# A change to a kernel

A Trainium2 kernel in Tile for eight cores. Each change is traced through the code before it is run; then its result is given, and at the end why.

## The reference

~~~python
import numpy as np
import jax
import jax.numpy as jnp
def _softmax(x, axis=-1):
    return jax.nn.softmax(x, axis=axis)
def _gelu(x):
    return jax.nn.gelu(x, approximate=True)
def _silu(x):
    return jax.nn.silu(x)
def _sigmoid(x):
    return jax.nn.sigmoid(x)
def _layernorm(x, axis=-1, eps=1e-05):
    m = jnp.mean(x, axis=axis, keepdims=True)
    v = jnp.var(x, axis=axis, keepdims=True)
    return (x - m) / jnp.sqrt(v + eps)
def _scatter_add(tgt, idx, src, axis=0):
    return tgt.at[idx].add(src)
def _segment_sum(src, seg, n):
    return jax.ops.segment_sum(src, seg, n)
kernel_name = 'mk_metaformer_d1_conv_nchw384_r2_16ce35'
def setup_float32(seed: int=0):
    np.random.seed(seed)
    _w = jnp.asarray
    def _rec_inputs():
        import jax
        import jax.numpy as jnp
        _gk = jax.random.key(0)
        x = -0.0001538 + 1 * jax.random.normal(jax.random.fold_in(_gk, 1), (16, 192, 32, 32), jnp.float32)
        return x
    x = _rec_inputs()
    def _L0_conv_setup():
        import jax, jax.numpy as jnp
        import numpy as np
        NUM_HEADS = 8
        EPS = 1e-12
        def _l2norm(t):
            n = jnp.sqrt(jnp.sum(t * t, axis=-1, keepdims=True))
            return t / jnp.maximum(n, EPS)
        key = jax.random.key(0)
        ks = jax.random.split(key, 4)
        B, C, H, W = (16, 192, 32, 32)
        x = jax.random.normal(ks[0], (B, C, H, W), dtype=jnp.float32)
        temperature = jnp.ones((NUM_HEADS, 1, 1), dtype=jnp.float32)
        qkv_w = jax.random.normal(ks[1], (3 * C, C), dtype=jnp.float32) * (1.0 / np.sqrt(C))
        qkv_b = jnp.zeros((3 * C,), dtype=jnp.float32)
        proj_w = jax.random.normal(ks[2], (C, C), dtype=jnp.float32) * (1.0 / np.sqrt(C))
        proj_b = jnp.zeros((C,), dtype=jnp.float32)
        return {'x': x, 'temperature': temperature, 'qkv_w': qkv_w, 'qkv_b': qkv_b, 'proj_w': proj_w, 'proj_b': proj_b}
    _L0_conv_all = _L0_conv_setup()
    _L0_conv_in = {k: v for k, v in _L0_conv_all.items() if k in ('temperature', 'qkv_w', 'qkv_b', 'proj_w', 'proj_b')}
    del _L0_conv_all
    def _L0_ffn_setup():
        import jax, jax.numpy as jnp
        import numpy as np
        NUM_EXPERTS = 4
        TOP_K = 2
        DIM = 192
        HID = 4 * DIM
        key = jax.random.key(0)
        ks = jax.random.split(key, 5)
        B, S = (16, 1024)
        scale_in = 1.0 / np.sqrt(DIM)
        scale_hid = 1.0 / np.sqrt(HID)
        return {'x': jax.random.normal(ks[0], (B, S, DIM), dtype=jnp.float32), 'gate_w': jax.random.normal(ks[1], (DIM, NUM_EXPERTS), dtype=jnp.float32) * scale_in, 'gate_b': jnp.zeros((NUM_EXPERTS,), dtype=jnp.float32), 'w1': jax.random.normal(ks[2], (NUM_EXPERTS, DIM, HID), dtype=jnp.float32) * scale_in, 'b1': jnp.zeros((NUM_EXPERTS, HID), dtype=jnp.float32), 'w2': jax.random.normal(ks[3], (NUM_EXPERTS, HID, DIM), dtype=jnp.float32) * scale_hid, 'b2': jnp.zeros((NUM_EXPERTS, DIM), dtype=jnp.float32)}
    _L0_ffn_all = _L0_ffn_setup()
    _L0_ffn_in = {k: v for k, v in _L0_ffn_all.items() if k in ('gate_w', 'gate_b', 'w1', 'b1', 'w2', 'b2')}
    del _L0_ffn_all
    return {'x': x, 'L0_conv_temperature': _L0_conv_in['temperature'], 'L0_conv_qkv_w': _L0_conv_in['qkv_w'], 'L0_conv_qkv_b': _L0_conv_in['qkv_b'], 'L0_conv_proj_w': _L0_conv_in['proj_w'], 'L0_conv_proj_b': _L0_conv_in['proj_b'], 'L0_ffn_gate_w': _L0_ffn_in['gate_w'], 'L0_ffn_gate_b': _L0_ffn_in['gate_b'], 'L0_ffn_w1': _L0_ffn_in['w1'], 'L0_ffn_b1': _L0_ffn_in['b1'], 'L0_ffn_w2': _L0_ffn_in['w2'], 'L0_ffn_b2': _L0_ffn_in['b2']}
def reference_float32(x, L0_conv_temperature, L0_conv_qkv_w, L0_conv_qkv_b, L0_conv_proj_w, L0_conv_proj_b, L0_ffn_gate_w, L0_ffn_gate_b, L0_ffn_w1, L0_ffn_b1, L0_ffn_w2, L0_ffn_b2):
    import jax
    import jax.numpy as jnp
    def _L0_conv_ref(x, temperature, qkv_w, qkv_b, proj_w, proj_b):
        import jax, jax.numpy as jnp
        import numpy as np
        NUM_HEADS = 8
        EPS = 1e-12
        def _l2norm(t):
            n = jnp.sqrt(jnp.sum(t * t, axis=-1, keepdims=True))
            return t / jnp.maximum(n, EPS)
        B, C, H, W = x.shape
        nH = NUM_HEADS
        hd = C // nH
        N = H * W
        x_flat = x.reshape(B, C, N).transpose(0, 2, 1)
        qkv = x_flat @ qkv_w.T + qkv_b
        qkv = qkv.reshape(B, N, 3, nH, hd).transpose(2, 0, 3, 1, 4)
        q, k, v = (qkv[0], qkv[1], qkv[2])
        q = _l2norm(q)
        k = _l2norm(k)
        attn = jnp.einsum('bhnd,bhmd->bhnm', q, k) * temperature
        attn = jax.nn.softmax(attn, axis=-1)
        out = jnp.einsum('bhnm,bhmd->bhnd', attn, v)
        out = out.transpose(0, 2, 1, 3).reshape(B, N, C)
        out = out @ proj_w.T + proj_b
        return out.transpose(0, 2, 1).reshape(B, C, H, W)
    def _L0_ffn_ref(x, gate_w, gate_b, w1, b1, w2, b2):
        import jax, jax.numpy as jnp
        import numpy as np
        NUM_EXPERTS = 4
        TOP_K = 2
        DIM = 192
        HID = 4 * DIM
        scores = jnp.einsum('bsd,de->bse', x, gate_w) + gate_b
        probs = jax.nn.softmax(scores, axis=-1)
        topk_vals, topk_idx = jax.lax.top_k(probs, TOP_K)
        mask = jnp.sum(jax.nn.one_hot(topk_idx, NUM_EXPERTS, dtype=probs.dtype), axis=-2)
        masked = probs * mask
        masked = masked / (jnp.sum(masked, axis=-1, keepdims=True) + 1e-09)
        h = jax.nn.gelu(jnp.einsum('bsd,edh->ebsh', x, w1) + b1[:, None, None, :], approximate=False)
        y = jnp.einsum('ebsh,ehd->ebsd', h, w2) + b2[:, None, None, :]
        out = jnp.einsum('bse,ebsd->bsd', masked, y)
        return out
    def _gn(v, G=32, eps=1e-05):
        B_, C_, H_, W_ = v.shape
        g = v.reshape(B_, G, C_ // G, H_, W_)
        m = jnp.mean(g, axis=(2, 3, 4), keepdims=True)
        s = jnp.var(g, axis=(2, 3, 4), keepdims=True)
        return ((g - m) / jnp.sqrt(s + eps)).reshape(v.shape)
    def _ln_c(v, eps=1e-06):
        m = jnp.mean(v, axis=1, keepdims=True)
        s = jnp.var(v, axis=1, keepdims=True)
        return (v - m) / jnp.sqrt(s + eps)
    def _ln_t(v, eps=1e-05):
        m = jnp.mean(v, axis=-1, keepdims=True)
        s = jnp.var(v, axis=-1, keepdims=True)
        return (v - m) / jnp.sqrt(s + eps)
    def _to_tokens(v):
        B_, C_, H_, W_ = v.shape
        return v.reshape(B_, C_, H_ * W_).transpose(0, 2, 1)
    def _from_tokens(t, like):
        B_, C_, H_, W_ = like.shape
        return t.transpose(0, 2, 1).reshape(B_, C_, H_, W_)
    x = x + _L0_conv_ref(_ln_c(x), L0_conv_temperature, L0_conv_qkv_w, L0_conv_qkv_b, L0_conv_proj_w, L0_conv_proj_b)
    t = _to_tokens(x)
    t = t + _L0_ffn_ref(_ln_t(t), L0_ffn_gate_w, L0_ffn_gate_b, L0_ffn_w1, L0_ffn_b1, L0_ffn_w2, L0_ffn_b2)
    x = _from_tokens(t, x)
    return x
_drawn_inputs = setup_float32
def setup_float32(seed=0):
    import zlib
    import numpy as np
    out = dict(_drawn_inputs(seed))
    spreads = {'L0_conv_temperature': (1.0, 0.2),
     'L0_conv_qkv_b': (0.0, 0.1),
     'L0_conv_proj_b': (0.0, 0.1),
     'L0_ffn_gate_b': (0.0, 0.1),
     'L0_ffn_b1': (0.0, 0.1),
     'L0_ffn_b2': (0.0, 0.1)}
    factors = {}
    for name, (base, spread) in spreads.items():
        noise = np.random.default_rng([zlib.crc32(name.encode()), seed]).standard_normal(out[name].shape)
        drawn = base * np.exp(spread * noise) if base else spread * noise
        out[name] = jnp.asarray(drawn.astype(out[name].dtype))
    for name, factor in factors.items():
        out[name] = (out[name] * factor).astype(out[name].dtype)
    return out
def setup_inputs():
    return {k: jnp.asarray(v).astype(jnp.bfloat16) for k, v in setup_float32(0).items()}
def reference(**inputs):
    out = reference_float32(**{k: v.astype(jnp.float32) for k, v in inputs.items()})
    return jax.tree.map(lambda v: v.astype(jnp.bfloat16), out)
~~~

## The kernel

This version passes the check below. Parts that the changes do not touch are left out, as marked.

~~~python
import math
from concourse import bass, mybir
from concourse.masks import make_identity
BF = mybir.dt.bfloat16
F32 = mybir.dt.float32
I32 = mybir.dt.int32
ACT = mybir.ActivationFunctionType
OP = mybir.AluOpType
AX = mybir.AxisListType
ET = mybir.EngineType
def input_shard_spec():
    return {"x": (("core_a", "core_b", "hbm"), None, None, None)}
def kernel(tc, ins, outs):
    nc = tc.nc
    out = outs[0]
    x = ins["x"]
    p = "L0_conv_"
    f = "L0_ffn_"
    PE, DVE, SC, POOL, SP = nc.tensor, nc.vector, nc.scalar, nc.gpsimd, nc.sync
    with (
        tc.sbuf_pool(name="const", bufs=1) as cp,
        tc.sbuf_pool(name="work", bufs=2) as wk,
# ... lines 23 to 28 left out
    ):
        SC.preload_act_table(ACT.Abs_reciprocal_sqrt)
        xs = [cp.tile([96, 2, 1024], BF, name=f"x{b}") for b in range(2)]
        xv = [x[b].rearrange("(t p) h w -> p t (h w)", p=96) for b in range(2)]
        wq = cp.tile([96, 6, 192], BF, name="wq")
# ... lines 34 to 38 left out
        braw = cp.tile([128, 2], BF, name="braw")
        DVE.memset(braw[:], 0.0)
        traw = cp.tile([128, 1], BF, name="traw")
# ... lines 42 to 48 left out
        temp1 = cp.tile([128, 8], BF, name="temp1")
# ... lines 50 to 53 left out
        qkvb = cp.tile([128, 384], BF, name="qkvb")
        SP.dma_start(out=qkvb[:], in_=ins[p + "qkv_b"][0:384].unsqueeze(0).broadcast_to([128, 384]))
        SP.dma_start(out=xs[1][:], in_=xv[1])
        wp = cp.tile([96, 2, 192], BF, name="wp")
        SP.dma_start(out=wp[:], in_=ins[p + "proj_w"].rearrange("(t p) c -> p t c", p=96))
        ident = cp.tile([128, 128], BF, name="ident")
        wTp = cp.tile([96, 2, 2, 4, 32], BF, name="wTp")
        blk = cp.tile([128, 128], BF, name="blk")
        ones = cp.tile([96, 96], BF, name="ones")
        eps6 = cp.tile([96, 1], F32, name="eps6")
# ... lines 64 to 73 left out
        def mis(shape, dt, name):
            if state["bank"] == "s":
                return ps_s.tile(shape, dt, name=name, tag="s")
            state["f2"] = None
            return ps_m.tile(shape, dt, name=name, tag="m")
        def rsqrt(dst, src, shape, tag):
            y0 = sm.tile(shape, F32, name="y0", tag=tag + "y0", bufs=1)
            a = sm.tile(shape, F32, name="ra", tag=tag + "ra", bufs=1)
            y1 = sm.tile(shape, F32, name="y1", tag=tag + "y1", bufs=1)
            def guess():
                DVE.tensor_scalar(y0[:].bitcast(I32), src.bitcast(I32), -0.5, float(0x5F3759DF), OP.mult, OP.add)
            def it(cur, nxt):
                DVE.scalar_tensor_tensor(a[:], cur, -0.5, cur, OP.mult, OP.mult)
                DVE.tensor_tensor(a[:], a[:], src, OP.mult)
                DVE.scalar_tensor_tensor(nxt, a[:], 1.5, cur, OP.add, OP.mult)
            return [lambda: (guess(), it(y0[:], y1[:])), lambda: it(y1[:], dst)]
        warm = cp.tile([128, 512], BF, name="warm")
        DVE.memset(warm[:], 0.0)
        wps = ps_o.tile([128, 512], F32, name="wps", tag="o")
        for i in range(8):
            PE.matmul(wps[:], warm[:, 0:128], warm[:], start=i == 0, stop=i == 7)
        def busy(n):
            for _ in range(n):
                PE.matmul(wps[:], warm[:, 0:128], warm[:], start=True, stop=True)
        wsum = sm.tile([96, 6], F32, name="wsum", bufs=1)
        wmean = sm.tile([96, 6], F32, name="wmean", bufs=1)
        wc = cp.tile([96, 6, 192], BF, name="wc")
        wT = cp.tile([96, 2, 576], BF, name="wT")
        def centre(ts, t0, n):
            DVE.tensor_reduce(wsum[:, t0 : t0 + n], wq[:, t0 : t0 + n, :], AX.X, OP.add)
            DVE.tensor_scalar(wmean[:, t0 : t0 + n], wsum[:, t0 : t0 + n], 1.0 / 192, None, OP.mult)
            for t in ts:
                DVE.tensor_scalar(wc[:, t, :], wq[:, t, :], wmean[:, t : t + 1], None, OP.subtract)
        centre((0, 2), 0, 4)
        psA = ps_m.tile([96, 2, 2, 96], BF, name="psA", tag="m")
        for cc in range(2):
            for i, t in enumerate((0, 2)):
                PE.transpose(psA[:, cc, i, :], wc[:, t, cc * 96 : (cc + 1) * 96], ident[0:96, 0:96])
        xsq = cp.tile([96, 2, 1024], BF, name="xsq0", tag="hT1")
        xn = cp.tile([96, 2, 1024], BF, name="xn", tag="hT0")
# ... lines 114 to 116 left out
        for cc in range(2):
# ... lines 118 to 120 left out
        for hf in range(2):
            sl = slice(hf * 512, hf * 512 + 512)
            s = ps_s.tile([96, 2, 512], F32, name="lnps", tag="s")
# ... lines 124 to 128 left out
        m2 = [wk.tile([96, 512], F32, name="m2", tag="uqb") for _ in range(2)]
        var = [wk.tile([96, 512], F32, name="var", tag="urn") for _ in range(2)]
        rstd0 = [wk.tile([96, 512], BF, name="rstd0", tag="osb") for _ in range(2)]
        m24 = cp.tile([128, 1], F32, name="m24")
        DVE.tensor_reduce(m24[:], id24, AX.XY, OP.add)
        tv = cp.tile([128, 1], F32, name="tv")
        DVE.tensor_copy(tv[:], traw[:])
        bv2 = cp.tile([128, 2], F32, name="bv2")
        DVE.tensor_copy(bv2[:], braw[:])
        na = cp.tile([128, 1], F32, name="na")
        DVE.scalar_tensor_tensor(na[:], tv[:], -1.0, tv[:], OP.mult, OP.min)
        tm = cp.tile([128, 1], F32, name="tm")
        DVE.tensor_scalar(tm[:], tv[:], -1.0, 1.0, OP.mult, OP.add)
        bqo = cp.tile([128, 1], F32, name="bqo")
        bsq = cp.tile([128, 2], F32, name="bsq")
        tq = cp.tile([128, 1], F32, name="tq")
# ... lines 145 to 147 left out
        tempf = cp.tile([128, 8], F32, name="tempf")
        DVE.tensor_copy(tempf[:], temp1[:])
        tabs = cp.tile([128, 8], F32, name="tabs")
        DVE.scalar_tensor_tensor(tabs[:], tempf[:], -1.0, tempf[:], OP.mult, OP.max)
        tneg = cp.tile([128, 8], F32, name="tneg")
        DVE.tensor_scalar(tneg[:], tabs[:], -1.0, None, OP.mult)
        tflag = cp.tile([1, 2], F32, name="tflag")
        DVE.tensor_reduce(tflag[:, 0:1], tabs[0:1, :], AX.X, OP.max)
        tflagi = cp.tile([1, 1], I32, name="tflagi")
# ... lines 157 to 164 left out
        m24n = cp.tile([128, 1], F32, name="m24n")
# ... lines 166 to 180 left out
        qkT = [cp.tile([128, 4, 1024], BF, name=f"qkT{b}") for b in range(2)]
        def unit_a(w, hf):
            sl = slice(hf * 512, hf * 512 + 512)
            s = ps_s.tile([128, 2, 512], F32, name="un", tag="s")
# ... lines 185 to 192 left out
            sq = wk.tile([128, 512], BF, name="usq", tag="usq")
            SC.activation(sq[:], s[:, 0, :], ACT.Square, bias=bsq[:, w : w + 1])
            qb = wk.tile([128, 512], F32, name="uqb", tag="uqb")
# ... lines 196 to 200 left out
        def unit_b(w, hf, u):
            s, sq, qb = u
            sl = slice(hf * 512, hf * 512 + 512)
            PE.matmul(s[:, 1, :], blk[:], sq[:], start=True, stop=True)
            rn = wk.tile([128, 512], F32, name="urn", tag="urn")
            SC.activation(rn[:], s[:, 1, :], ACT.Abs_reciprocal_sqrt)
            DVE.scalar_tensor_tensor(qkT[0][:, 2 * w, sl], rn[:], 1e12, qb[:], OP.min, OP.mult)
        def wt_prep(ts, dst):
            ps = ps_m.tile([96, 2, 2, 96], BF, name="wps", tag="m")
            for cc in range(2):
                for i, t in enumerate(ts):
                    PE.transpose(ps[:, cc, i, :], wc[:, t, cc * 96 : (cc + 1) * 96], ident[0:96, 0:96])
            for cc in range(2):
                DVE.tensor_copy(dst(cc), ps[:, cc, :, :])
# ... lines 215 to 230 left out
        va = [cp.tile([128, 8, 8, 32], BF, name=f"va{b}") for b in range(2)]
# ... lines 232 to 234 left out
        qkn = cp.tile([128, 8, 4, 4, 32], BF, name="qkn")
        POOL.memset(qkn[:, :, :, :, 24:32], 0.0)
        POOL.memset(qkn[:, :, 2:4, :, 24:25], 1.0)
        sel4 = cp.tile([128, 4], BF, name="sel4")
        POOL.tensor_copy(sel4[:].unsqueeze(2), id24)
        gwa = cp.tile([128, 4], BF, name="gwa")
        gwb = cp.tile([128, 4], BF, name="gwb")
        gwr = cp.tile([128, 4], BF, name="gwr")
# ... lines 243 to 246 left out
        w1x = cp.tile([128, 3, 4, 3, 128], BF, name="w1x")
        wrow = cp.tile([128, 4, 768], BF, name="wrow", tag="every0")
# ... lines 249 to 262 left out
        pb = cp.tile([128, 192], BF, name="pb")
        POOL.memset(pb[:], 0.0)
        SP.dma_start(out=pb[24:25, :], in_=ins[p + "proj_b"][:].unsqueeze(0))
        bv = cp.tile([128, 2, 128], BF, name="bv")
# ... lines 267 to 273 left out
        w2 = cp.tile([128, 4, 6, 192], BF, name="w2")
        for e in range(4):
            SP.dma_start(out=w2[:, e, :, :], in_=ins[f + "w2"][e].rearrange("(k p) c -> p k c", p=128))
        b2b = cp.tile([16, 4, 192], BF, name="b2b")
# ... lines 278 to 280 left out
        aT = [cp.tile([128, 2, 512], BF, name=f"aT{k}") for k in range(2)]
        yt = cp.tile([128, 4, 384], BF, name="yt")
        POOL.memset(yt[:, :, 319:320], 1.0)
        POOL.memset(yt[:, :, 383:384], 1.0)
        yT = [cp.tile([128, 3, 512], BF, name="yT0")]
        x1 = [cp.tile([128, 4, 192], F32, name=f"x1_{k}", tag=f"x1_{k % 3}") for k in range(4)]
        hT = {}
        gat = [cp.tile([128, 4, 4], F32, name=f"gat{k}") for k in range(4)]
        pw = cp.tile([128, 2, 192], BF, name="pw")
        gws = {}
        def prep_wt(ts, g):
            def go():
                for t in ts:
                    if t % 2:
                        DVE.tensor_scalar(wc[:, t, :], wq[:, t, :], wmean[:, t : t + 1], None, OP.subtract)
                ps = mis([96, 2, 2, 96], BF, "wps")
                for cc in range(2):
                    for i, t in enumerate(ts):
                        PE.transpose(ps[:, cc, i, :], wc[:, t, cc * 96 : (cc + 1) * 96], ident[0:96, 0:96])
                for cc in range(2):
                    dst = wT[:, cc, 0:384].rearrange("p (w g o) -> p w g o", w=2, g=2)[:, :, g, :]
                    DVE.tensor_copy(dst, ps[:, cc, :, :])
            return go
        def prep_offsets():
            for t in range(8):
                POOL.tensor_copy(qkn[:, t, 0:2, :, 24], tneg[:].rearrange("p (g h) -> p g h", g=2))
        def prep_proj():
            wpp = cp.tile([96, 2, 8, 32], BF, name="wpp")
# ... lines 309 to 319 left out
        def prep_bias():
            ps = mis([128, 192], F32, "wps")
            for g in range(2):
                PE.matmul(ps[:], bv[:, g, :], pw[:, g, :], start=g == 0, stop=g == 1)
            t = sm.tile([128, 192], F32, name="pbt", bufs=1)
            DVE.tensor_tensor(t[:], ps[:], pb[:], OP.add)
            DVE.tensor_tensor(pw[:, 0, :], pw[:, 0, :], t[:], OP.add)
        def prep_w1(e, u, i, eng):
            wr = wrow[:, e, :].rearrange("p (j u q) -> p u j q", u=2, q=128)
            sl = slice(64 * u, 64 * u + (63 if i == 2 else 64))
            eng.tensor_tensor(w1x[sl, i, e, :, :], w1x[sl, i, e, :, :], wr[sl, u, :, :], OP.subtract)
        def prep_gates():
            ga = sm.tile([128, 4], F32, name="ga", bufs=1)
            DVE.tensor_tensor(ga[:], gwa[:], gwr[:], OP.subtract)
            hi = cp.tile([128, 4], BF, name="gahi")
            DVE.tensor_copy(hi[:], ga[:])
            lo = cp.tile([128, 4], BF, name="galo")
            DVE.tensor_tensor(lo[:], ga[:], hi[:], OP.subtract)
            gb = sm.tile([64, 4], F32, name="gb", bufs=1)
            DVE.tensor_tensor(gb[:], gwb[0:64, :], gwr[0:64, :], OP.subtract)
            bb = cp.tile([128, 4], BF, name="gbb")
            DVE.memset(bb[:], 0.0)
            DVE.tensor_copy(bb[0:64, :], gb[:])
            gl = cp.tile([64, 4], BF, name="gblo")
# ... lines 344 to 346 left out
            zr = cp.tile([1, 4], BF, name="gbz")
# ... lines 348 to 350 left out
        class Qk:
            def __init__(self, b):
                self.b = b
                self.qk = cp.tile([128, 8, 4, 96], BF, name=f"qk{b}", tag="qk")
                self.n2 = cp.tile([128, 4, 8, 4], F32, name=f"n2{b}", tag="n2")
                self.rn = cp.tile([128, 4, 8, 4], F32, name=f"rn{b}", tag="rn")
                self.rstd = cp.tile([128, 8], F32, name=f"rstd{b}", tag="rstd")
                self.red = []
            def square(self):
                self.x2 = cp.tile([96, 2, 1024], BF, name=f"xsq{self.b}", tag="hT1")
                for h in range(2):
                    sl = slice(h * 512, (h + 1) * 512)
                    POOL.tensor_tensor(self.x2[:, :, sl], xs[1][:, :, sl], xs[1][:, :, sl], OP.mult)
            def stats(self):
                ps = mis([128, 8, 4], F32, "stps")
                for t in range(8):
                    sl = slice(t * 128, (t + 1) * 128)
                    for cc in range(2):
                        PE.matmul(ps[:, t, 0:2], xs[1][:, cc, sl], ones[:, 0:2], start=cc == 0, stop=cc == 1)
                    for cc in range(2):
                        PE.matmul(ps[:, t, 2:4], self.x2[:, cc, sl], ones[:, 0:2], start=cc == 0, stop=cc == 1)
                self.st = sm.tile([128, 8, 4], F32, name="stsb", bufs=1)
                DVE.tensor_copy(self.st[:], ps[:])
            def stats_items(self):
                v2 = sm.tile([128, 8], F32, name="v2")
                def go():
                    mu = sm.tile([128, 8], F32, name="mu", bufs=1)
                    DVE.tensor_scalar(mu[:], self.st[:, :, 0], 1.0 / 192, None, OP.mult)
                    mu2 = sm.tile([128, 8], F32, name="mu2", bufs=1)
                    DVE.tensor_tensor(mu2[:], mu[:], mu[:], OP.mult)
                    vr = sm.tile([128, 8], F32, name="vr", bufs=1)
                    DVE.scalar_tensor_tensor(vr[:], self.st[:, :, 2], 1.0 / 192, mu2[:], OP.mult, OP.subtract)
                    DVE.tensor_scalar(v2[:], vr[:], 0.0, 1e-6, OP.max, OP.add)
                return [go] + rsqrt(self.rstd[:], v2[:], [128, 8], "st")
            def part(self, ts, runs, gs):
# ... lines 386 to 402 left out
                for j, t in enumerate(ts):
# ... lines 404 to 410 left out
                    sqt = wk.tile([128, n, 96], BF, name="sqt", tag="sqt", bufs=4)
                    DVE.tensor_tensor(sqt[:], dst, dst, OP.mult)
                    self.red.append((t, gs, sqt))
            def reduce(self, left=0):
                while len(self.red) > left:
                    t, gs, sqt = self.red.pop(0)
                    DVE.tensor_reduce(
                        self.n2[:, gs, t, :], sqt[:].rearrange("p g (h d) -> p g h d", d=24), AX.X, OP.add
                    )
            def norm_items(self, gs):
                n = len(range(4)[gs])
                nn = sm.tile([128, n, 8, 4], F32, name="nn", tag=f"nn{n}", bufs=1)
                rs = self.rs = sm.tile([128, n, 8, 4], F32, name="rs", tag=f"rs{n}", bufs=1)
                def floor():
                    self.reduce()
                    DVE.tensor_scalar(nn[:], self.n2[:, gs, :, :], 1e-24, None, OP.max)
                def fin():
                    for i, g in enumerate(range(4)[gs]):
                        if g < 2:
                            tb = tempf[:, 4 * g : 4 * g + 4].unsqueeze(1).broadcast_to([128, 8, 4])
                            DVE.tensor_tensor(rs[:, i, :, :], rs[:, i, :, :], tb, OP.mult)
                return [floor] + rsqrt(rs[:], nn[:], [128, n, 8, 4], f"nr{n}") + [fin]
            def scale(self, t, gs, eng):
                for i, g in enumerate(range(4)[gs]):
                    eng.tensor_tensor(
                        qkn[:, t, g, :, 0:24],
                        self.qk[:, t, g, :].rearrange("p (h d) -> p h d", d=24),
                        self.rs[:, i, t, :].unsqueeze(2).broadcast_to([128, 4, 24]),
                        OP.mult,
                    )
            def trans(self, j, gs):
                n = len(range(4)[gs])
                ps = mis([128, n, 512], BF, "tps")
                for i, g in enumerate(range(4)[gs]):
                    for t in range(4):
                        PE.transpose(
                            ps[:, i, t * 128 : (t + 1) * 128],
                            qkn[:, j * 4 + t, g, :, :].rearrange("p h d -> p (h d)"),
                            ident[:],
                        )
                DVE.tensor_copy(qkT[self.b][:, gs, j * 512 : (j + 1) * 512], ps[:])
# ... lines 452 to 470 left out
                    def go(ts=tuple(range(t, t + per))):
                        self.part(ts, runs, gs)
                        self.reduce(2)
# ... lines 474 to 488 left out
        mx = cp.tile([128, 8, 8], F32, name="mx")
        mxb = cp.tile([128, 8, 8], BF, name="mxb")
        def fallback(b, gs, nts):
            with tc.If(flag != 0):
                for g in gs:
                    for hh in range(4):
                        h = 4 * g + hh
                        r = slice(32 * hh, 32 * hh + 24)
                        for nt in nts:
                            ps = ps_s.tile([128, 2, 512], F32, name="mps", tag="s")
                            for m in range(2):
                                PE.matmul(
                                    ps[:, m, :],
                                    qkT[b][r, g, nt * 128 : (nt + 1) * 128],
                                    qkT[b][r, 2 + g, m * 512 : (m + 1) * 512],
                                    start=True,
                                    stop=True,
                                )
                            DVE.tensor_reduce(mx[:, h, nt : nt + 1], ps[:], AX.XY, OP.max)
                            DVE.tensor_scalar(mxb[:, h, nt : nt + 1], mx[:, h, nt : nt + 1], -1.0, None, OP.mult)
                for g in gs:
                    for nt in nts:
                        sl = slice(nt * 128, (nt + 1) * 128)
                        em = wk.tile([128, 4, 32], BF, name="emx", tag="usq")
                        DVE.memset(em[:], 0.0)
                        DVE.tensor_copy(em[:, :, 24], mxb[:, 4 * g : 4 * g + 4, nt])
                        ps = ps_s.tile([128, 128], F32, name="eps", tag="s")
                        PE.matmul(ps[:], em[:].rearrange("p h d -> p (h d)"), ident[:], start=True, stop=True)
                        DVE.scalar_tensor_tensor(
                            qkT[b][:, g, sl], qkT[b][:, g, sl], m24n[:, 0:1], ps[:], OP.mult, OP.add
                        )
        back, pend, now_seq = [], [], [0]
        qs = {key: [] for key in ("v0", "prep", "tr", "norm", "proj", "gate", "stat", "part", "v", "ffn2")}
        end = {key: 0.0 for key in qs}
        fs = {"T": 0.0, "D": 0.0, "cols": 0, "tol": 0.2}
        KEEP = (800, 800)
        def dve(us):
            us *= 1.0 if now_seq[0] < 4 else 0.8
            fs["D"] = max(fs["D"], fs["T"]) + us
            return fs["D"]
        def head(key):
            lst = qs[key]
            return lst[0] if lst and end[key] + lst[0][1] <= fs["T"] + fs["tol"] else None
        def run(key):
            c, gap, fn, us = qs[key].pop(0)
            if us:
                end[key] = dve(us)
            fn()
        def free_items(ahead=1.0):
            for key in qs:
                while head(key) and head(key)[0] == 0 and (fs["D"] - fs["T"] < ahead or head(key)[3] == 0):
                    run(key)
        def pick(keys=None):
            for key in keys or qs:
                it = head(key)
                if it and it[0]:
                    fs["cols"] += it[0]
                    run(key)
                    return True
            return False
        def slot(two=False, base=0.9, least=1.9, keys=None):
            fs["cols"] = 0
            if back:
                back.pop(0)()
            pick(keys)
            if two:
                state["bank"] = "s"
                pick()
                state["bank"] = "m"
            free_items(1.6 if now_seq[0] < 4 else 2.8)
            fs["T"] += max(least, base + fs["cols"] / 1700)
        def keep(dst):
            while fs["cols"] < KEEP[now_seq[0] < 4]:
                n = min(512, KEEP[now_seq[0] < 4] - fs["cols"])
                PE.matmul(dst[:, 0:n], warm[:, 0:128], warm[:, 0:n], start=True, stop=True, skip_group_check=True)
                fs["cols"] += n
        def burn(n):
            ps = ps_s.tile([128, 512], F32, name="dps", tag="s")
            for _ in range(n):
                PE.matmul(ps[:], warm[:, 0:128], warm[:], start=True, stop=True, skip_group_check=True)
        banks_all = ["m", "s", "s", "s"]
        def wide(n=1, keys=None):
            for _ in range(n):
                banks_all.append(banks_all.pop(0))
                state["bank"] = banks_all[-1]
                fs["cols"] = 0
                if now_seq[0] > 3:
                    fs["tol"] = 0.1
                    free_items(2.0)
                if not pick(keys):
                    fs["T"] += 0.3
                state["bank"] = "m"
                if now_seq[0] < 4:
                    free_items(2.0)
                else:
                    fs["tol"] = 0.9
                fs["T"] += fs["cols"] / 1700
        def left(keys):
            return [it for key in keys for it in qs[key] if it[0]]
        def finish(keys):
            while any(qs[key] for key in keys):
                wide(1, keys)
        def pv(st, mt, pts):
            blk, b, g, o, done = st
            n = blk[2] * 128
            w = 4 // blk[2]
            for u in range(w):
                for h in range(4):
                    PE.matmul(
                        o[32 * h : 32 * h + 32, 0:n],
                        va[b][:, mt + u, g * 4 + h, :],
                        pts[h // 2][:, h % 2, u * n : u * n + n],
                        start=mt + u == 0,
                        stop=mt + u == 7,
                        skip_group_check=True,
                    )
            if mt + w == 8:
                osb = wk.tile([128, 512], BF, name="osb", tag="osb")
                DVE.tensor_copy(osb[:, 0:n], o[:, 0:n])
                done(osb)
        def flush(n=1):
            while pend and n:
                pv(*pend.pop(0))
                n -= 1
        def quad(b, blk, g, mt, st):
# ... lines 614 to 616 left out
            tiles = [ps_s.tile([128, 2, 512], F32, name="s", tag="s") for _ in range(2)]
            keep(tiles[0][:, 0, :])
            for u in range(4 // nt):
                for j in range(2):
                    for hp in (1, 0):
                        r = slice(32 * (2 * hp + j), 32 * (2 * hp + j) + 25)
                        PE.matmul(
                            tiles[hp][:, j, u * n : u * n + n],
                            qkT[b][r, 2 + g, (mt + u) * 128 : (mt + u + 1) * 128],
                            qkT[b][r, g, q0 : q0 + n],
                            start=True,
                            stop=True,
                            skip_group_check=True,
                        )
            pts = []
            for hp in range(2):
                pt = pp.tile([128, 2, 512], BF, name="pt", tag="pt")
                SC.activation(pt[:], tiles[hp][:], ACT.Exp)
                pts.append(pt)
            two = len(left(("norm", "proj", "gate", "ffn2"))) > 2 and now_seq[0] >= 4
            if state["due"]:
                two = len(left(state["set"])) + state["more"] > state["due"]
                state["due"] -= 1
            if len(pend) >= 2:
                flush()
            if mt == 0:
                st[3] = ps_o.tile([128, 512], F32, name="o", tag="o")
            pend.append((st, mt, pts))
            slot(two)
        def norm_items(blk, g, osb):
            s_, t0, nt = blk
            n, c0 = nt * 128, t0 * 128
            cell = {}
            def den():
                ps = mis([128, 4 * nt], F32, "dnps")
                for nt_ in range(nt):
                    PE.matmul(
                        ps[:, nt_ * 4 : nt_ * 4 + 4],
                        osb[:, nt_ * 128 : (nt_ + 1) * 128],
                        sel4[:],
                        start=True,
                        stop=True,
                    )
                r = sm.tile([128, 16], F32, name="rden", bufs=2)
                DVE.reciprocal(r[:, 0 : 4 * nt], ps[:])
                rb = cell["r"] = wk.tile([128, 16, 32], BF, name="rdenb", tag="rdenb")
                DVE.tensor_copy(
                    rb[:, 0 : 4 * nt, :], r[:, 0 : 4 * nt].unsqueeze(2).broadcast_to([128, 4 * nt, 32])
                )
            def mul():
                ps = mis([128, n], F32, "bcps")
                for t in range(nt):
                    PE.matmul(
                        ps[:, t * 128 : (t + 1) * 128],
                        cell["r"][:, t * 4 : t * 4 + 4, :].rearrange("p h d -> p (h d)"),
                        ident[:],
                        start=True,
                        stop=True,
                    )
                DVE.tensor_tensor(aT[s_ % 2][:, g, c0 : c0 + n], osb[:, 0:n], ps[:], OP.mult)
            return [(100, 0.1, den, 0.55), (128 * nt, 0.1, mul, 0.15 * nt)]
        def proj_items(blk):
# ... lines 679 to 681 left out
            mv = cp.tile([128, nt, 2], F32, name=f"mv{id_}", tag=f"mv{nt}")
            rs = cp.tile([128, nt], F32, name=f"rsn{id_}", tag=f"rsn{nt}")
            a, y, xr = aT[s_ % 2], yt, x1[s_]
            def proj(t):
                ps = mis([128, 2, 192], F32, "pps")
                for j in range(2):
# ... lines 688 to 690 left out
                    for g in range(2):
                        PE.matmul(
                            ps[:, j, :], a[:, g, sl], pw[:, g, :], start=g == 0, stop=False, skip_group_check=True
                        )
                    for cc in range(2):
                        PE.matmul(
                            ps[:, j, cc * 96 : (cc + 1) * 96],
                            xs[b][:, cc, xl],
                            ident[0:96, 0:96],
                            start=False,
                            stop=cc == 1,
                            skip_group_check=True,
                        )
                DVE.tensor_copy(xr[:, t0 + t : t0 + t + 2, :], ps[:])
                for j in range(2):
                    st = sm.tile([128, 6], F32, name="st")
                    DVE.bn_stats(st[:], ps[:, j, :])
                    DVE.bn_aggr(mv[:, t + j, :], st[:])
            ve = sm.tile([128, nt], F32, name="ve", tag=f"ve{nt}")
            def var_eps():
                DVE.tensor_scalar(ve[:], mv[:, :, 1], 1e-5, None, OP.add)
            def norm(t):
                for c0, d0, n in ((0, 0, 128), (128, 256, 63)):
                    DVE.tensor_scalar(
                        y[:, t0 + t, d0 : d0 + n],
                        xr[:, t0 + t, c0 : c0 + n],
                        mv[:, t, 0:1],
                        rs[:, t : t + 1],
                        OP.subtract,
                        OP.mult,
                    )
            def dup(t):
                t2 = slice(t0 + t, t0 + t + 2)
                POOL.tensor_copy(y[:, t2, 128:192], y[:, t2, 64:128])
                POOL.tensor_copy(y[:, t2, 192:256], y[:, t2, 0:64])
                POOL.tensor_copy(y[:, t2, 320:383], y[:, t2, 256:319])
            def tr(c0, n):
                ps = mis([128, n, nt * 128], BF, "trps")
                for cc in range(n):
                    for t in range(nt):
                        PE.transpose(
                            ps[:, cc, t * 128 : (t + 1) * 128],
                            y[:, t0 + t, (c0 + cc) * 128 : (c0 + cc + 1) * 128],
                            ident[:],
                        )
                DVE.tensor_copy(yT[s_ % 2][:, c0 : c0 + n, t0 * 128 : (t0 + nt) * 128], ps[:])
            its = [(1000, 0.1 if t == 0 else -2, lambda t=t: proj(t), 1.5) for t in range(0, nt, 2)]
            for fn, us in zip([var_eps] + rsqrt(rs[:], ve[:], [128, nt], f"ln{nt}"), (0.2, 0.85, 0.65)):
                its.append((0, -2, fn, us))
            for t in range(nt):
                its.append((0, -2, lambda t=t: norm(t), 0.48))
                if t % 2:
                    its.append((0, -2, lambda t=t: dup(t - 1), 0.0))
            if nt == 4:
                its += [(1000, 0.8, lambda: tr(0, 2), 0.6), (500, -2, lambda: tr(2, 1), 0.35)]
            else:
                its += [(750, 0.8, lambda: tr(0, 3), 0.5)]
            return its
        def gate_items(blk):
            s_, t0, nt = blk
# ... lines 751 to 753 left out
            def tmp(shape, name):
                return sm.tile(shape, F32, name=name, tag=f"{name}{nt}", bufs=2)
            def gates():
                ps = mis(b3, F32, "gps")
                for t in range(nt):
                    sl = slice((t0 + t) * 128, (t0 + t + 1) * 128)
                    PE.matmul(ps[:, t, :], yT[s_ % 2][:, 0, sl], gws["a"][:], start=True, stop=False)
                    PE.matmul(ps[:, t, :], yT[s_ % 2][:, 0, sl], gws["al"][:], start=False, stop=False)
                    PE.matmul(ps[:, t, :], yT[s_ % 2][:, 2, sl], gws["b"][:], start=False, stop=True)
                gs = cell["s"] = tmp(b3, "gs")
                DVE.tensor_copy(gs[:], ps[:])
            def g1():
                gs = cell["s"]
                m1 = tmp([128, nt], "m1")
                DVE.tensor_reduce(m1[:], gs[:], AX.X, OP.max)
                sc = cell["c"] = tmp(b3, "sc")
                DVE.tensor_tensor(sc[:], gs[:], m1[:].unsqueeze(2).broadcast_to(b3), OP.subtract)
            def tanh():
                th = cell["th"] = tmp(b3, "th")
                SC.activation(th[:], cell["c"][:], ACT.Tanh, scale=0.5)
            def ex():
                th = cell["th"]
                a = tmp(b3, "exa")
                DVE.tensor_scalar(a[:], th[:], -1.0, 1.0, OP.mult, OP.add)
                r = tmp(b3, "exr")
                DVE.reciprocal(r[:], a[:])
                e = cell["e"] = tmp(b3, "ex")
                DVE.scalar_tensor_tensor(e[:], th[:], 1.0, r[:], OP.add, OP.mult)
            def g1b():
                sc = cell["c"]
                s2 = tmp(b3, "s2")
                DVE.tensor_scalar(s2[:], sc[:], 0.0, -3.0e38, OP.is_ge, OP.mult)
                s3 = tmp(b3, "s3")
                DVE.tensor_tensor(s3[:], s2[:], sc[:], OP.add)
                m2_ = tmp([128, nt], "m2_")
                DVE.tensor_reduce(m2_[:], s3[:], AX.X, OP.max)
                mk = tmp(b3, "mk")
                DVE.tensor_tensor(mk[:], sc[:], m2_[:].unsqueeze(2).broadcast_to(b3), OP.is_ge)
                cell["k"] = mk
            def g2():
                ex, mk = cell["e"], cell["k"]
                em = tmp(b3, "em")
                DVE.tensor_tensor(em[:], mk[:], ex[:], OP.mult)
                se = tmp([128, nt], "se")
                DVE.tensor_reduce(se[:], ex[:], AX.X, OP.add)
                cell["m"], cell["d"] = em, se
            def g2b():
                em, se = cell["m"], cell["d"]
                sme = tmp([128, nt], "sme")
                DVE.tensor_reduce(sme[:], em[:], AX.X, OP.add)
                dn = tmp([128, nt], "dn")
                DVE.scalar_tensor_tensor(dn[:], se[:], 1e-9, sme[:], OP.mult, OP.add)
                rd = tmp([128, nt], "rd")
                DVE.reciprocal(rd[:], dn[:])
                DVE.tensor_tensor(
                    gk[:, t0 : t0 + nt, :], em[:], rd[:].unsqueeze(2).broadcast_to(b3), OP.mult
                )
            def g3():
                gb = sm.tile([128, 4 * nt], BF, name="gb", tag=f"gb{nt}", bufs=2)
                DVE.tensor_copy(gb[:], gk[:, t0 : t0 + nt, :].rearrange("p t e -> p (t e)"))
                ps = mis([4 * nt, 128], BF, "gtps")
                PE.transpose(ps[:], gb[:], ident[:])
                gT = gTs[blk] = cp.tile([16, 128], BF, name=f"gT{s_}{t0}", tag=f"gT{len(gTs) % 2}")
                DVE.tensor_copy(gT[0 : 4 * nt, :], ps[:])
# ... lines 818 to 821 left out
        def half_done(blk):
            halves[blk] = halves.get(blk, 0) + 1
            if halves[blk] == 2:
                qs["ffn2"].extend(ffn2_items(blk))
        def ffn1_chunk(blk, c):
            s_, t0, nt = blk
            n, c0 = nt * 128, t0 * 128
            if c == 0 and t0 == 0:
                while s_ > 1 and s_ - 2 not in sent_all:
                    wide()
                hT[s_] = cp.tile([128, 24, 512], BF, name=f"hT_{s_}", tag=f"hT{s_ % 2}")
            s = ps_s.tile([128, 2, 512], F32, name="s", tag="s")
# ... lines 834 to 849 left out
        ots = {}
        sent_all = []
        gTs = {}
        def ffn2(blk, t, es, defer=False):
            s_ = blk[0]
            if s_ not in ots:
                ots[s_] = cp.tile([128, 4, 192], BF, name=f"ot{s_}", tag="ot", bufs=2)
# ... lines 857 to 863 left out
            for i, e in enumerate(es):
                for q in range(6):
                    PE.matmul(
# ... lines 867 to 870 left out
                        stop=q == 5,
                        skip_group_check=True,
                    )
            def evac():
                for i, e in enumerate(es):
                    dst = ots[s_][:, t, :] if e == 3 else x1[s_][:, t, :]
                    DVE.scalar_tensor_tensor(
                        dst, ps[:, i, :], gat[s_][:, t, e : e + 1], x1[s_][:, t, :], OP.mult, OP.add
                    )
            if defer:
                return evac
            evac()
        def fin(blk, t0, n):
            s_, b0, nt = blk
            ps = mis([96, 2, n * 128], F32, "trps")
            for t in range(n):
                for cc in range(2):
                    c = slice(cc * 96, (cc + 1) * 96)
                    dst = ps[:, cc, t * 128 : (t + 1) * 128]
                    PE.matmul(dst, ots[s_][:, t0 + t, c], ident[:], start=True, stop=False, skip_group_check=True)
                    PE.matmul(
                        dst,
                        b2b[0 : 4 * nt, t0 + t - b0, c],
                        gTs[blk][0 : 4 * nt, :],
                        start=False,
                        stop=True,
                        skip_group_check=True,
                    )
            send(s_, ps, t0 * 128, n * 128)
        def ffn2_items(blk):
            s_, t0, nt = blk
            items = []
            for t in range(t0, t0 + nt):
                items += [(1150, -9, lambda t=t, e=e: ffn2(blk, t, (e, e + 1)), 0.8) for e in (0, 2)]
                if t % 2:
                    items.append((600, 0.1, lambda t=t: fin(blk, t - 1, 2), 0.4))
            items.append((0, -9, lambda: sent_all.append(s_), 0.0))
            return items
        ov = out.rearrange("(r b) (c p) h w -> b p r c (h w)", b=2, p=96)
        def send(k, ps, c0, n):
            b, nh = k // 2, k % 2
            i = state["sent"] = state["sent"] + 1
            mine = cp.tile([96, 2, n], BF, name=f"mine{i}", tag=f"mine{i % 2}")
            every = cp.tile([96, 8, 2, n], BF, name=f"every{i}", tag=f"every{i % 2}")
            DVE.tensor_copy(mine[:], ps[:])
            with tc.collective(replica_groups=[list(range(8))], shared_outs=[every[:]], sems=1) as cc:
                (recv,) = cc.sems
                cc.remote_dma_broadcast_einops(every[:], mine[:], remote_sem=recv, repeat="R p c f -> S p R c f")
                cc.wait_inc(recv, 16, acquire=[every[:]])
            for c in range(2):
                SP.dma_start(out=ov[b, :, :, c, nh * 512 + c0 : nh * 512 + c0 + n], in_=every[:, :, c, :])
        q0, q1 = Qk(0), Qk(1)
        yT.append(cp.tile([128, 3, 512], BF, name="yT1", tag="qk"))
        odd = slice(1, 4, 2)
        def spawn(key, lst):
            return (0, -9, lambda: qs[key].extend(lst), 0.0)
        def v_items(q):
            return [(450, -9, lambda t=t: q.v((t, t + 1)), 0.6) for t in range(0, 8, 2)]
# ... lines 929 to 933 left out
        def start_b1():
            end["stat"] = end["prep"] = fs["T"]
            qs["stat"] += [(0, -9, q1.square, 0.01), (300, -9, prep_wt((0, 2), 0), 0.5), (700, 4.5, q1.stats, 0.1)]
            qs["stat"] += [(0, -2, fn, us) for fn, us in zip(q1.stats_items(), (0.9, 0.9, 0.7))]
            qs["stat"] += [spawn("part", parts1), spawn("v", v_items(q1))]
            qs["prep"] += [(400, 11, prep_proj, 0.8), (400, 0.1, prep_bias, 0.5), (0, -9, prep_gates, 1.0)]
            for e in range(4):
                for u in range(2):
                    for i in range(3):
                        eng = POOL
                        back.append(lambda e=e, u=u, i=i, eng=eng: prep_w1(e, u, i, eng))
        ready, ready_ = [], []
        def admit():
            if ready and ready[0] == (3, 0, 2):
                ready_.append(ready.pop(0))
                qs["gate"].extend(gate_items((3, 0, 2)))
        def after(blk, g):
            def done(osb):
                end["norm"] = max(end["norm"], dve(0.6))
                qs["norm"].extend(norm_items(blk, g, osb))
                if g == 1:
                    qs["norm"].append((0, -9, lambda: start_proj(blk), 0.0))
            def start_proj(blk):
                end["proj"] = max(end["proj"], end["norm"])
                qs["proj"].extend(proj_items(blk))
                qs["proj"].append((0, 0.1, lambda: ready.append(blk), 0.0))
            return done
        light = [key for key in qs if key != "ffn2"]
        def ffn_block(blk):
            qs["gate"].extend(gate_items(blk))
            for c in range(12):
                ffn1_chunk(blk, c)
                if c:
                    flush()
                    slot(base=1.0, least=1.1, keys=light)
            half_done(blk)
# ... lines 970 to 973 left out
        for i, (k, g) in enumerate(seq):
            now_seq[0] = i
            blk = blocks[k]
            s_, t0, nt = blk
            b = s_ // 2
            if i == 0:
                fallback(0, (0,), range(8))
                state.update(due=16, set=set0, more=30)
            elif i == 2:
                while not q0.done:
                    wide(1, ("tr",))
                burn(2)
                fallback(0, (1,), range(8))
                state.update(due=16, set=set1 + ("prep", "norm", "proj"), more=30)
            elif i == 4:
                finish(set1)
                burn(2)
                fallback(1, (0, 1), range(8))
                fs["tol"] = 0.9
            st = [blk, b, g, None, after(blk, g)]
            for mt in range(0, 8, 4 // nt):
                quad(b, blk, g, mt, st)
                if (i, mt) == (0, 5):
                    start_b1()
                if ready and ready[0][0] < 3 and not back and i >= 4 and len(left(("gate", "ffn2"))) < 2:
                    ffn_block(ready.pop(0))
                admit()
        def go(key, bank="m"):
            while qs[key] and not qs[key][0][0]:
                run(key)
            state["bank"] = bank
            run(key)
            state["bank"] = "m"
            while qs[key] and not qs[key][0][0]:
                run(key)
        def f2(blk, t, es, bank):
            state["bank"] = bank
            r = ffn2(blk, t, es, True)
            state["bank"] = "m"
            return r
        A, B = blocks[3:]
# ... lines 1015 to 1051 left out
~~~

## The check

Each version is built for the chip and then run in the instruction-level simulator with its race detector on. The run must end, and the outputs must be finite and agree with the reference within bounds. A version can fail by a data race, a semaphore race, a deadlock, NaN or inf, wrong values, a read of memory that it has not written, or a refusal by the build. The simulator fills memory that was never written with NaN and refuses most reads of bytes that still belong to an earlier tile. Tile gives a tile its slot at its first write; tiles of one tag take their slots in the order in which the code first writes them, while other ready work may be reordered; a deadlock over slots is found when the kernel is built.

## Change 1, to the kernel above

~~~diff
--- before.py
+++ after.py
@@ -633,7 +633,9 @@
                 pt = pp.tile([128, 2, 512], BF, name="pt", tag="pt")
                 SC.activation(pt[:], tiles[hp][:], ACT.Exp)
                 pts.append(pt)
-            two = len(left(("norm", "proj", "gate", "ffn2"))) > 2 and now_seq[0] >= 4
+            two = now_seq[0] >= 4 and len(left(("norm", "proj", "gate"))) > 1
+            if now_seq[0] >= 8:
+                two = len(left(("norm", "proj", "gate", "ffn2"))) > 8 - 4 * (now_seq[0] - 8) - mt // 2
             if state["due"]:
                 two = len(left(state["set"])) + state["more"] > state["due"]
                 state["due"] -= 1
@@ -883,19 +885,25 @@
         def fin(blk, t0, n):
             s_, b0, nt = blk
             ps = mis([96, 2, n * 128], F32, "trps")
-            for t in range(n):
-                for cc in range(2):
-                    c = slice(cc * 96, (cc + 1) * 96)
-                    dst = ps[:, cc, t * 128 : (t + 1) * 128]
-                    PE.matmul(dst, ots[s_][:, t0 + t, c], ident[:], start=True, stop=False, skip_group_check=True)
-                    PE.matmul(
-                        dst,
-                        b2b[0 : 4 * nt, t0 + t - b0, c],
-                        gTs[blk][0 : 4 * nt, :],
-                        start=False,
-                        stop=True,
-                        skip_group_check=True,
-                    )
+            at = [(t, cc) for t in range(n) for cc in range(2)]
+            for t, cc in at:
+                PE.matmul(
+                    ps[:, cc, t * 128 : (t + 1) * 128],
+                    ots[s_][:, t0 + t, cc * 96 : (cc + 1) * 96],
+                    ident[:],
+                    start=True,
+                    stop=False,
+                    skip_group_check=True,
+                )
+            for t, cc in at:
+                PE.matmul(
+                    ps[:, cc, t * 128 : (t + 1) * 128],
+                    b2b[0 : 4 * nt, t0 + t - b0, cc * 96 : (cc + 1) * 96],
+                    gTs[blk][0 : 4 * nt, :],
+                    start=False,
+                    stop=True,
+                    skip_group_check=True,
+                )
             send(s_, ps, t0 * 128, n * 128)
         def ffn2_items(blk):
             s_, t0, nt = blk
~~~

### Trace

1. The diff, hunk by hunk.
 - Hunk 1, in `quad`: the boolean `two` for steps with `now_seq[0] >= 4` is computed from the queue lengths of "norm", "proj" and "gate". From step 8 it comes from those plus "ffn2" against `8 - 4 * (now_seq[0] - 8) - mt // 2`. It touches no buffer itself. It decides whether `slot` emits a second queued item with `state["bank"] = "s"`.
 - Hunk 2, in `fin`: the same matmuls with the same operands, but all the `start=True` matmuls now come first and all the `start=False` ones after them. It touches the PSUM tile `trps` (tag "m" or "s"), and reads `ots`, `ident`, `b2b` and `gTs[blk]`.

2. Hunk 1, the values. At `now_seq[0] = 4`, "norm", "proj" and "gate" must hold more than one PE item between them for `two` to be true. At step 8, `mt = 0`, the bound is 8. At step 8, `mt = 4`, it is 6. At step 9, `mt = 0`, it is 4. `state["due"]` may still override `two` afterwards, as before. For steps below 4 both forms give False.

3. Hunk 1, does a second pick endanger a slot? `mis` takes `ps_s.tile(..., tag="s")` under bank "s". By then `quad` has already issued both `SC.activation(pt[:], tiles[hp][:], ACT.Exp)` reads of its own two "s" tiles, so their last readers precede the new tile in the code. The second-pick path already existed, and `wide` also places items on "s". No new kind of holder is created.

4. Hunk 1, can the changed emission order break a rotating tile? "ot" has two buffers and `gT` alternates by `len(gTs) % 2`. In the main loop a new `ffn_block` starts only with `len(left(("gate", "ffn2"))) < 2`, and `ffn1_chunk` drains with `while s_ > 1 and s_ - 2 not in sent_all: wide()`. Within one queue, items keep their order through `qs[key].pop(0)`. The rest of the gate code, the block list and the tail are left out, so the exact interleaving there cannot be replayed. The printed lines show no cycle.

5. Hunk 2, shape and banks. `ps = mis([96, 2, n * 128], F32, "trps")`. The items in `ffn2_items` call `fin(blk, t - 1, 2)`, so n = 2. A partition holds 2 * 256 * 4 = 2048 bytes, exactly one bank. The Trainium skill's PSUM page gives 2 KiB per bank. Whether the tile sits under "m" or "s", it is padded to start on a bank, so all four destinations lie in the same bank:
 - (t=0, cc=0): bytes 0 to 511
 - (t=0, cc=1): bytes 1024 to 1535
 - (t=1, cc=0): bytes 512 to 1023
 - (t=1, cc=1): bytes 1536 to 2047
 Each has 96 output partitions, which are quadrants 0, 1 and 2 in every case.

6. Question: what does each `start=True` do to its neighbours? The PSUM page of the Trainium skill states that such a first matmul clears the written-bits of the whole 2 KiB bank over the quadrants it writes, not the data, then sets the bits of its own columns. It also says that a later matmul without that flag adds where the bit is set and overwrites where it is clear. Matmuls on TensorE start and complete in program order, so the order in the code is the order of the bits.

7. Old order by hand. (0,0) start sets its bits; the b2b matmul on (0,0) adds at once. (0,1) start clears the whole bank, but group (0,0) is already complete and its data stays; the b2b matmul on (0,1) adds. The same holds for (1,0) and (1,1). All four were right.

8. New order by hand, with `at = [(0,0), (0,1), (1,0), (1,1)]`.
 - Start (0,0): bits set on columns 0 to 127.
 - Start (0,1): bank cleared, bits set on columns 256 to 383 only.
 - Start (1,0): bank cleared, bits set on columns 128 to 255 only.
 - Start (1,1): bank cleared, bits set on columns 384 to 511 only.
 - b2b into (0,0): bits clear, so the transposed `ots` data is overwritten with the gate-weighted bias alone.
 - b2b into (0,1): overwritten likewise.
 - b2b into (1,0): overwritten likewise.
 - b2b into (1,1): bits set, so it adds correctly.
 Three quarters of the tile lose the residual plus the expert sum.

9. Does anything rescue this? The groups share columns with nobody, but they do share bank and quadrants, and quadrant separation is what would save them. Here it is absent. By contrast `pv` opens groups on `o[32 * h : 32 * h + 32, 0:n]`, one quadrant per `h`, so its interleaving is safe. `proj` finishes each `j` before the next starts. The `skip_group_check=True` on both new matmuls asks that the groups not be checked, so a refusal over the open groups is not to be expected.

10. Could n = 1 escape, if the tail uses it? The tile is then 1 KiB in one bank with two groups. The second start clears the first group's bits, so half is lost.

11. Where the result goes. `send` copies `ps` with `DVE.tensor_copy(mine[:], ps[:])`, broadcasts it and stores it to `out`. All 512 columns have been written, so no NaN and no unwritten read arises. Operands, start partitions and dtypes are those of the former loop. PE writes and the DVE read of the bank remain ordered by the tile dependency.

12. Magnitude. `ots` holds the full token value `x1` plus the weighted experts, of order one and more. What replaces it is a gate-weighted `b2` of about 0.1. No rounding bound would cover that.

13. Ranking. The lost accumulation in `fin` is certain on every schedule. A slot cycle from the changed `two` is only a remote possibility in code that is left out. The forecast is a finished run with finite, wrong outputs.

Verdict before the run: it gives wrong values (chance of passing: 3 in 100).

### Result

The version gave wrong values.

~~~text
AssertionError: relative error 8.631921e-01 > 2e-2
assert 0.8631920810513052 < 0.02
~~~

## Trying a fix

Steps 6 and 8 found it: three repeated `start=True` flags in `fin` clear earlier groups' bits, so the relative error is 8.631921e-01 against 2e-2. With all the groups of a bank and its quadrants open together, as in the new order, only the bank's first write should clear; `(cc * n + t) % 4 == 0` selects it.

~~~diff
--- before.py
+++ after.py
@@ -892,5 +892,5 @@
                     ots[s_][:, t0 + t, cc * 96 : (cc + 1) * 96],
                     ident[:],
-                    start=True,
+                    start=(cc * n + t) % 4 == 0,
                     stop=False,
                     skip_group_check=True,
~~~

For n = 2 only (0,0) clears the bank. The other three `ots` matmuls find clear bits and overwrite their own columns; every b2b matmul then finds set bits and adds. The order of the change stays, and no tile or byte count moves. The risk is that the scheduler does not keep the clearing matmul ahead of its column-disjoint neighbours, or that hunk 1 hides a fault. Queue order makes the first unlikely. Chance of passing: 93 in 100.

The patched version passed the check.

The run confirms that one clearing write at the start of the bank removes the wrong values; the patched version was not run on a chip. The patch cures the fault and gives up nothing of the change: all `ots` matmuls still come before the `b2b` ones, and hunk 1 stays, though no run tested it alone. That the flag also suits another n in left-out calls of `fin` is not shown separately.

## Why change 1 failed

The rule that decides the case is on the PSUM page of the Trainium skill: a `start=True` matmul clears the written-bits of its whole bank over the quadrants that it writes, and a later matmul without the flag overwrites where the bit is clear. Before the change each `start=False` partner followed its `start=True` at once, so a later clear met only finished groups. The page gives this as measured on trn2, with wrong numbers and no error, so a chip would be harmed too; not run there.

The trace in hindsight. The forecast was right. Step 8 decided it, with the bank arithmetic of step 5 and the rule in step 6. The size of the error fits as well: three of four groups lost would give about sqrt(0.75) = 0.866. The result bears out step 9's expectation that the open groups would not be refused. It also shows no deadlock from the changed `two`, which steps 4 and 13 left open because of left-out lines; the patched version keeps that hunk and passes. Step 10 rested on a possible n = 1 in unseen code. Step 12's bias size follows from the 0.1 spread of `L0_ffn_b2`.

To carry over. When matmuls of several accumulation groups are regrouped, check whether their outputs share a PSUM bank and quadrant; if so, finish each group before the next `start=True` there; or, where the groups use disjoint columns, set `start=True` only on the first matmul issued there; or, on trn2, zero the region with a VectorE memset first and set `start=True` on no matmul.
